# Macaron block: half-step MoE feed-forward, rotary biased attention, half-step MoE feed-forward

A Trainium2 kernel in raw Bass, and a series of changes to it. Each change is traced through the code, then its result is given.

The kernel carries 8 batches of 256 tokens through a mixture-of-experts feed-forward, an attention and a second feed-forward, each adding into the SBUF buffer `xres`. Each engine runs its own `prologue` and then `iteration` for every batch; PE does the matmuls and transposes into eight PSUM banks, Activation evaluates gelu and exp and takes high parts, VectorE does low parts, gating and maxima, Pool turns variances into reciprocal deviations and does bfloat16 splits, and SP moves data. A feed-forward call works through 16 units (8 experts by 2 token tiles), which fill `hid`, and 11 down-projection steps, which alternate between the two `psT` banks. Order between engines comes from semaphores that only count up, so each wait value is a constant, or a batch or call number times the increments per batch or call, plus an offset.

## The inputs

The reference program's inputs, by name, type and shape:

~~~text
L0_attn_x: float32 [8, 256, 128]
L0_attn_qkv_w: float32 [384, 128]
L0_attn_proj_w: float32 [128, 128]
L0_attn_proj_b: float32 [128]
L0_attn_slopes: float32 [16]
L0_ffn_router_w: float32 [128, 8]
L0_ffn_w1: float32 [8, 128, 352]
L0_ffn_v1: float32 [8, 128, 352]
L0_ffn_w2: float32 [8, 352, 128]
L0_ffn_bias: float32 [128]
~~~

## The kernel

This version passes the check below. Parts that the changes do not touch are left out, as marked.

~~~python
from contextlib import ExitStack
import concourse.bass as bass
from concourse import mybir
F32 = mybir.dt.float32
F32R = mybir.dt.float32r
BF16 = mybir.dt.bfloat16
U32 = mybir.dt.uint32
ALU = mybir.AluOpType
ACT = mybir.ActivationFunctionType
AX = mybir.AxisListType
B, N, D = 8, 256, 128
P = 128
TB = N // P
H, HD = 16, 8
E, F = 8, 352
UNITS = E * TB
FT = E * F
CH = FT // P
STEPS = CH // 2
EPS = 1e-5
VW = 32
PAIRS = [(0, 0), (1, 0), (2, 0), (0, 1), (1, 1), (0, 2)]
QK_ROWS = len(PAIRS) * HD
S_ROWS = QK_ROWS + 6
E_ROWS = S_ROWS + 2
ROUTE = 10
P1A = 8
M_AT, LN_AT, PV_AT, O_AT = 11, 3, 9, 12
XT_AT, V_AT, QK_AT = 4, 6, 7
LOOP = False
CQ, CK, CQR, CKR, CV, CP, CR, CEND = 0, 128, 256, 384, 512, 640, 768, 776
def macaron(nc, x, small_w, w1, v1, w2, ffn_bias, proj_b, slopes, ident, dist, dist_t, rope, expert_ids,
            far, ones_rows, out):
    ctx = ExitStack()
    with ctx:
        ctx.enter_context(nc.allow_low_precision(reason="exact splits"))
        def sb(name, shape, dt=F32):
            return ctx.enter_context(nc.sbuf_tensor(name, shape, dt))
        def sem(name):
            return ctx.enter_context(nc.semaphore(name))
# ... lines 41 to 82 left out
        gw = [sb(f"gw{w}", [P, 2, TB, E]) for w in range(2)]
        gate = [sb(f"gate{w}", [P, TB, E]) for w in range(2)]
        rc = sb("rc", [P, 2, N])
        lev = sb("lev", [P, 3, 2, N], BF16)
        qs, ks = sb("qs", [E_ROWS, H, N], BF16), sb("ks", [E_ROWS, H, N], BF16)
        vaug = sb("vaug", [P, TB, H, VW])
        mx = sb("mx", [P, TB, H])
        nm = sb("nm", [P, TB, H])
        ml = sb("ml", [H, 2, N], BF16)
        oT = sb("oT", [P, 2 * N])
        rsn = oT[:, :].rearrange("p (s n) -> p s n", s=2)
        far_v, far_l = rsn[0:H], lev[0:H]
        rden = sb("rden", [P, 2, 4 * TB * 2, 1])
        att = xn
        aT_hi, aT_lo = xT_hi[1], xT_lo[1]
        d_lev = nc.dram_tensor("d_lev", (2, 3, P, N), BF16, kind="Internal").ap()
        d_far = nc.dram_tensor("d_far", (3, 2, H, N), BF16, kind="Internal").ap()
        d_max = nc.dram_tensor("d_max", (2, H, N), BF16, kind="Internal").ap()
        def pb(name):
            return ctx.enter_context(nc.psum_tensor(name, [P, 512], F32))
        psA, psV, psY = pb("psA"), pb("psV"), pb("psY")
        psT = [pb("psT0"), pb("psT1")]
        psS = [pb("psS0"), pb("psS1")]
        psM = pb("psM")
        xin_landed, xrest_landed, small_landed, const_landed = (sem(n) for n in (
            "xin_landed", "xrest_landed", "small_landed", "const_landed"))
        up_landed = [sem(f"up_landed{e}") for e in range(E)]
        down_landed = sem("down_landed")
        wsm_hi_done, wsm_lo_done = sem("wsm_hi_done"), sem("wsm_lo_done")
        wup_hi_done, wup_lo_done = sem("wup_hi_done"), sem("wup_lo_done")
        wdn_hi_done, wdn_lo_done = sem("wdn_hi_done"), sem("wdn_lo_done")
        pool_const, near_done, far_val, far_step = sem("pool_const"), sem("near_done"), sem("far_val"), sem("far_step")
        far_out, rows_landed = sem("far_out"), sem("rows_landed")
        half_done = sem("half_done")
        a_full, v_full, gelu_done, hid_done = sem("a_full"), sem("v_full"), sem("gelu_done"), sem("hid_done")
        hT_full, hT_hi_done, hT_lo_done, down_done = sem("hT_full"), sem("hT_hi_done"), sem("hT_lo_done"), sem("down_done")
        yT_copied, y_full = sem("yT_copied"), sem("y_full")
        y_added, x2_done = sem("y_added"), sem("x2_done")
        LNS = ("f1", "at", "f2")
# ... lines 122 to 138 left out
        nm_done, mT_full, ml_hi, ml_done, ml_out, mrow_landed = (sem(n) for n in (
            "nm_done", "mT_full", "ml_hi", "ml_done", "ml_out", "mrow_landed"))
        s2_full, s2_biased, exp_done = sem("s2_full"), sem("s2_biased"), sem("exp_done")
        pv_full, oT_copied, o_full, rden_done, att_done = (sem(n) for n in (
            "pv_full", "oT_copied", "o_full", "rden_done", "att_done"))
        aT_full, aT_hi_done, aT_lo_done, proj_full = (sem(n) for n in ("aT_full", "aT_hi_done", "aT_lo_done", "proj_full"))
        stored = sem("stored")
        w1_v, v1_v = w1.rearrange("e d f -> d e f"), v1.rearrange("e d f -> d e f")
        w2_v = w2.rearrange("e f d -> (e f) d").rearrange("(c p) d -> p c d", p=P)
        out_v = out.rearrange("b (t p) d -> b p t d", p=P)
        block = ctx.enter_context(nc.Block())
        def iterations(eng, prologue, iteration):
            prologue()
            if LOOP:
                with eng.Fori(0, B - 2) as g:
                    iteration(g, True, True)
            else:
                for g in range(B - 2):
                    iteration(g, True, True)
            iteration(B - 2, True, False)
            iteration(B - 1, False, False)
        FIRST = (0, 0, True)
        def call_1(g):
            return g * 2 + 1, 1, False
        def call_2(g, more):
            return (g * 2 + 2, 0, False) if more else (g * 2 + 1, 1, False)
        @block.sync
        def _(sp):
            sp.dma_start(xres[:, 0:TB, :], x[0].rearrange("(t p) d -> p t d", p=P)).then_inc(xin_landed, 16)
            sp.dma_start(stage_sm, small_w).then_inc(small_landed, 16)
            sp.dma_start(idn[:, :], ident).then_inc(const_landed, 16)
            sp.dma_start(ids[:, :, :], expert_ids).then_inc(const_landed, 16)
            for e in range(E):
                sp.dma_start(stage_up[:, e, 0:F], w1_v[:, e, :]).then_inc(up_landed[e], 16)
                sp.dma_start(stage_up[:, e, F:2 * F], v1_v[:, e, :]).then_inc(up_landed[e], 16)
            sp.dma_start(stage_dn, w2_v).then_inc(down_landed, 16)
            sp.dma_start(xres[:, TB:, :], x[1:].rearrange("b (t p) d -> p (b t) d", p=P)).then_inc(xrest_landed, 16)
            sp.wait_ge(far_step, 5)
            sp.dma_start(d_far.rearrange("l s h n -> h l s n"), far_l).then_inc(far_out, 16)
            sp.wait_ge(far_out, 16)
            sp.dma_start(ks[QK_ROWS:QK_ROWS + 3, :, :], d_far[:, 0]).then_inc(rows_landed, 16)
            sp.dma_start(qs[QK_ROWS + 3:S_ROWS, :, :], d_far[:, 1]).then_inc(rows_landed, 16)
            def stack(b):
                sp.wait_ge(split_step, b * 5 + 5)
                for s in range(2):
                    sp.dma_start(d_lev[s].rearrange("l p n -> p l n"), lev[:, :, s, :]).then_inc(lev_out, 16)
                sp.wait_ge(lev_out, b * 32 + 32)
                for s, dst in ((0, qs), (1, ks)):
                    for t, pair in enumerate(PAIRS):
                        sp.dma_start(dst[t * HD:(t + 1) * HD, :, :],
                                     d_lev[s, pair[s]].rearrange("(d h) n -> d h n", h=H)).then_inc(stack_landed, 16)
            def prologue():
                stack(0)
            def iteration(g, more, more2):
                sp.wait_ge(ml_done, g + 1)
                sp.dma_start(d_max.rearrange("l h n -> h l n"), ml[:, :, :]).then_inc(ml_out, 16)
                sp.wait_ge(ml_out, g * 16 + 16)
                sp.dma_start(qs[S_ROWS:E_ROWS, :, :], d_max).then_inc(mrow_landed, 16)
                if more:
                    stack(g + 1)
                sp.wait_ge(y_added, call_2(g, more)[0] + 1)
                sp.dma_start(out_v[g], xres[:, bass.ds(g * TB, TB), :]).then_inc(stored, 16)
            iterations(sp, prologue, iteration)
            sp.wait_ge(stored, B * 16)
        @block.gpsimd
        def _(pool):
            nc.gpsimd.memset(mhalf[:, :], -0.5)
            nc.gpsimd.memset(one_row[:, :], 1.0)
            nc.gpsimd.memset(near[:, :, :], 0.0)
            nc.gpsimd.memset(vaug[:, :, :, :], 0.0).then_inc(far_val, 1)
            pool.wait_ge(far_val, 1)
            nc.gpsimd.memset(vaug[:, :, :, HD:HD + 1], 1.0).then_inc(half_done, 1)
            pool.wait_ge(pool_const, 96)
            def rstd_of(w, b):
                pool.wait_ge(mean_done[w], b * TB + TB)
                nc.gpsimd.tensor_scalar(veps[w][:, :], mv[w][:, :, 1], EPS, None, ALU.add).then_inc(eps_done[w], 1)
                pool.wait_ge(eps_done[w], b + 1)
                nc.gpsimd.tensor_tensor(rstd[w][:, :], veps[w][:, :], mhalf[:, :], ALU.pow).then_inc(rstd_done[w], 1)
            def split_qk(b):
                pool.wait_ge(cos_done, b + 1)
                pool.wait_ge(sin_done, b + 1)
                nc.gpsimd.tensor_tensor(rc[:, :, :], rc[:, :, :], rsn, ALU.add).then_inc(split_step, 1)
                pool.wait_ge(split_step, b * 5 + 1)
                nc.gpsimd.tensor_copy(lev[:, 0], rc[:, :, :]).then_inc(split_step, 1)
                pool.wait_ge(split_step, b * 5 + 2)
                nc.gpsimd.tensor_tensor(rc[:, :, :], rc[:, :, :], lev[:, 0], ALU.subtract).then_inc(split_step, 1)
                pool.wait_ge(split_step, b * 5 + 3)
                nc.gpsimd.tensor_copy(lev[:, 1], rc[:, :, :]).then_inc(split_step, 1)
                pool.wait_ge(split_step, b * 5 + 4)
                nc.gpsimd.tensor_tensor(lev[:, 2], rc[:, :, :], lev[:, 1], ALU.subtract).then_inc(split_step, 1)
            def prologue():
                rstd_of(0, 0)
                nc.gpsimd.tensor_scalar(half_bias[:, :], fbias[:, :], 0.5, None, ALU.mult).then_inc(half_done, 1)
                rstd_of(0, 1)
                for h in range(H):
                    nc.gpsimd.tensor_scalar(near[:, h + 1, :], dist_sb[:, :], slope_bc[:, h:h + 1], 8.0,
                                            ALU.mult, ALU.mult).then_inc(near_done, 1)
                    nc.gpsimd.tensor_scalar(near_t[:, h, :], dist_t_sb[:, :], slope_bc[:, h:h + 1], 8.0,
                                            ALU.mult, ALU.mult).then_inc(near_done, 1)
                nc.gpsimd.tensor_scalar(far_v, far_v, slope_col[:, :], 8.0, ALU.mult, ALU.mult).then_inc(far_step, 1)
                pool.wait_ge(far_step, 1)
                nc.gpsimd.tensor_copy(far_l[:, 0], far_v).then_inc(far_step, 1)
                pool.wait_ge(far_step, 2)
                nc.gpsimd.tensor_tensor(far_v, far_v, far_l[:, 0], ALU.subtract).then_inc(far_step, 1)
                pool.wait_ge(far_step, 3)
                nc.gpsimd.tensor_copy(far_l[:, 1], far_v).then_inc(far_step, 1)
                pool.wait_ge(far_step, 4)
                nc.gpsimd.tensor_tensor(far_l[:, 2], far_v, far_l[:, 1], ALU.subtract).then_inc(far_step, 1)
                pool.wait_ge(far_out, 16)
                rstd_of(1, 0)
                split_qk(0)
            def iteration(g, more, more2):
                if more2:
                    rstd_of(0, g + 2)
                rstd_of(2, g)
                if more:
                    rstd_of(1, g + 1)
                    split_qk(g + 1)
            iterations(pool, prologue, iteration)
        @block.scalar
        def _(act):
# ... lines 260 to 264 left out
            act.dma_start(far_v, far).then_inc(pool_const, 16)
            act.dma_start(rope_sb[:, :, :], rope).then_inc(const_landed, 16)
            act.dma_start(pb_row[:, :], proj_b.rearrange("(o d) -> o d", o=1)).then_inc(const_landed, 16)
            act.dma_start(qs[QK_ROWS:QK_ROWS + 3, :, :], ones_rows[0:3]).then_inc(rows_landed, 16)
            act.dma_start(ks[QK_ROWS + 3:E_ROWS, :, :], ones_rows[3:8]).then_inc(rows_landed, 16)
            copy, gelu, exp, ident_f = ACT.Copy, ACT.Gelu, ACT.Exp, ACT.Identity
            def xT_high(w, b):
                act.wait_ge(xT_full[w], b + 1)
                nc.scalar.activation(xT_hi[w][:, :], psM[:, 0:N], copy).then_inc(xT_hi_done[w], 1)
            def router_exp(r, b):
                act.wait_ge(nmx_done[r], b + 1)
                for t in range(TB):
                    nc.scalar.activation(ex[r][:, t, :], top[r][:, t, :], exp, bias=nmx[r][:, t:t + 1],
                                         accum_out=sm[r][:, t:t + 1]).then_inc(ex_done[r], 1)
            def gate_gelu(c, u):
                act.wait_ge(a_full, c[0] * UNITS + (u + 1))
                if u >= 2 or not c[2]:
                    act.wait_ge(hid_done, c[0] * UNITS + (u - 1))
                nc.scalar.activation(gel[:, u % 2, :], psA[:, 0:F], gelu).then_inc(gelu_done, 1)
            def hid_high(c, k):
                act.wait_ge(hT_full, c[0] * STEPS + (k + 1))
                s = (k + c[1]) % 2
                if k >= 2 or not c[2]:
                    act.wait_ge(down_done, c[0] * STEPS + (k - 1))
                nc.scalar.activation(hT_hi[:, s, :], psT[s][:, :], copy).then_inc(hT_hi_done, 1)
            def y_copy(c):
                act.wait_ge(down_done, c[0] * STEPS + STEPS)
                nc.scalar.activation(yT[:, :], psY[:, 0:N], ident_f, bias=half_bias[:, 0:1]).then_inc(yT_copied, 1)
            def values(b):
                act.wait_ge(v_psum, b + 1)
                nc.scalar.activation(vaug[:, :, :, 0:HD],
                                     psM[:, N:2 * N].rearrange("p (t h d) -> p t h d", t=TB, h=H), copy).then_inc(v_copied, 1)
            def max_high(b):
                act.wait_ge(mT_full, b + 1)
                nc.scalar.activation(ml[:, 0, :], psM[0:H, 0:N], copy).then_inc(ml_hi, 1)
            def attention_exp(b, j):
                act.wait_ge(s2_biased, b * 16 + (j + 1))
                hp, kt = j // 2, j % 2
                nc.scalar.activation(probs[:, kt, 2 * hp:2 * hp + 2, :],
                                     psS[j % 2][:, :].rearrange("p (h n) -> p h n", h=2), exp).then_inc(exp_done, 1)
            def oT_copy(b, half):
                act.wait_ge(pv_full, b * 2 + (half + 1))
                nc.scalar.activation(oT[:, :], psM[:, :], copy).then_inc(oT_copied, 1)
            def aT_high(b):
                act.wait_ge(aT_full, b + 1)
                nc.scalar.activation(aT_hi[:, :], psM[:, 0:N], copy).then_inc(aT_hi_done, 1)
            def prologue():
                act.wait_ge(small_landed, 16)
                nc.scalar.activation(wsm_hi[:, :], stage_sm, copy).then_inc(wsm_hi_done, 1)
                xT_high(0, 0)
                router_exp(0, 0)
                for e in range(E):
                    act.wait_ge(up_landed[e], 32)
                    nc.scalar.activation(wup_hi[:, e, :], stage_up[:, e, :], copy).then_inc(wup_hi_done, 1)
                    for u in (2 * e, 2 * e + 1):
                        gate_gelu(FIRST, u)
                act.wait_ge(down_landed, 16)
                nc.scalar.activation(wdn_hi[:, :, :], stage_dn, copy).then_inc(wdn_hi_done, 1)
                act.wait_ge(half_done, 2)
                for k in range(STEPS):
                    hid_high(FIRST, k)
                    if k == 3:
                        xT_high(0, 1)
                    if k == 5:
                        router_exp(0, 1)
                y_copy(FIRST)
                xT_high(1, 0)
                values(0)
            def iteration(g, more, more2):
                c1, c2 = call_1(g), call_2(g, more)
                for u in range(UNITS):
                    if more:
                        gate_gelu(c1, u)
                    if u == M_AT:
                        max_high(g)
                for j in range(16):
                    attention_exp(g, j)
                    if more and j % 2 == 0:
                        hid_high(c1, j // 2)
                    if more2 and j == LN_AT:
                        xT_high(0, g + 2)
                    if more2 and j == LN_AT + 3:
                        router_exp(0, g + 2)
                    if j == PV_AT:
                        oT_copy(g, 0)
                oT_copy(g, 1)
                if more:
                    hid_high(c1, 8)
                aT_high(g)
                if more:
                    hid_high(c1, 9)
                    hid_high(c1, 10)
                xT_high(2, g)
                if more:
                    y_copy(c1)
                router_exp(1, g)
                for u in range(UNITS):
                    gate_gelu(c2, u)
                    if more and u == XT_AT:
                        xT_high(1, g + 1)
                    if more and u == V_AT:
                        values(g + 1)
                for k in range(STEPS):
                    hid_high(c2, k)
                y_copy(c2)
            iterations(act, prologue, iteration)
        @block.vector
        def _(dve):
            def ln_stats(w, b):
                for t in range(TB):
                    nc.vector.bn_stats(bst[w][:, t, :], xres[:, b * TB + t, :]).then_inc(stats_done[w], 1)
                for t in range(TB):
                    dve.wait_ge(stats_done[w], b * TB + (t + 1))
                    nc.vector.bn_aggr(mv[w][:, t, :], bst[w][:, t, :]).then_inc(mean_done[w], 1)
            def ln_apply(w, b):
                dve.wait_ge(rstd_done[w], b + 1)
                for t in range(TB):
                    nc.vector.tensor_scalar(xn[:, t, :], xres[:, b * TB + t, :], mv[w][:, t, 0:1], rstd[w][:, t:t + 1],
                                            ALU.subtract, ALU.mult).then_inc(xn_done[w], 1)
            def xT_low(w, b):
                dve.wait_ge(xT_hi_done[w], b + 1)
                nc.vector.tensor_tensor(xT_lo[w][:, :], psM[:, 0:N], xT_hi[w][:, :].bitcast(F32), ALU.subtract).then_inc(
                    xT_lo_done[w], 1)
            def route_top(r, b):
                dve.wait_ge(logit_full[r], b + 1)
                for t in range(TB):
                    nc.vector.max(top[r][:, t, :], psM[:, N + 8 * t:N + 8 * t + 8]).then_inc(route[r], 1)
                dve.wait_ge(route[r], b * ROUTE + 2)
                nc.vector.tensor_scalar(nmx[r][:, :], top[r][:, :, 0], -1.0, None, ALU.mult).then_inc(nmx_done[r], 1)
                for t in range(TB):
                    nc.vector.max_index(ix[r][:, t, :], top[r][:, t, :], psM[:, N + 8 * t:N + 8 * t + 8]).then_inc(route[r], 1)
                dve.wait_ge(route[r], b * ROUTE + 4)
                nc.vector.tensor_copy(ixf[r][:, :, :], ix[r][:, :, 0:2]).then_inc(route[r], 1)
            def route_gate(r, b):
                dve.wait_ge(route[r], b * ROUTE + 5)
                nc.vector.tensor_tensor(eq[r][:, :, :, :], ids[:, None, :, :].broadcast_to([P, 2, TB, E]),
                                        ixf[r][:, :, :].rearrange("p t k -> p k t")[:, :, :, None].broadcast_to([P, 2, TB, E]),
                                        ALU.is_equal).then_inc(route[r], 1)
                dve.wait_ge(ex_done[r], b * TB + TB)
                nc.vector.tensor_scalar(sm[r][:, :], sm[r][:, :], 2.0, None, ALU.mult).then_inc(route[r], 1)
                dve.wait_ge(route[r], b * ROUTE + 7)
                nc.vector.reciprocal(rs[r][:, :], sm[r][:, :]).then_inc(route[r], 1)
                dve.wait_ge(route[r], b * ROUTE + 8)
                nc.vector.tensor_tensor(wts[r][:, :, :], ex[r][:, :, 0:2], rs[r][:, :, None].broadcast_to([P, TB, 2]),
                                        ALU.mult).then_inc(route[r], 1)
                dve.wait_ge(route[r], b * ROUTE + 9)
                nc.vector.tensor_tensor(gw[r][:, :, :, :], eq[r][:, :, :, :],
                                        wts[r][:, :, :].rearrange("p t k -> p k t")[:, :, :, None].broadcast_to([P, 2, TB, E]),
                                        ALU.mult).then_inc(route[r], 1)
                dve.wait_ge(route[r], b * ROUTE + 10)
                nc.vector.tensor_tensor(gate[r][:, :, :], gw[r][:, 0], gw[r][:, 1], ALU.add).then_inc(gate_done[r], 1)
            def gated(r, b, c, u):
                e, t = u // TB, u % TB
                if u == 0:
                    dve.wait_ge(gate_done[r], b + 1)
                    if not c[2]:
                        dve.wait_ge(hT_full, c[0] * STEPS)
                dve.wait_ge(gelu_done, c[0] * UNITS + (u + 1))
                dve.wait_ge(v_full, c[0] * UNITS + (u + 1))
                nc.vector.scalar_tensor_tensor(out=hid[:, t, e * F:(e + 1) * F], in0=psV[:, 0:F],
                                               scalar=gate[r][:, t, e:e + 1], in1=gel[:, u % 2, :],
                                               op0=ALU.mult, op1=ALU.mult).then_inc(hid_done, 1)
            def hid_low(c, k):
                dve.wait_ge(hT_hi_done, c[0] * STEPS + (k + 1))
                s = (k + c[1]) % 2
                nc.vector.tensor_tensor(hT_lo[:, s, :], psT[s][:, :], hT_hi[:, s, :].bitcast(F32), ALU.subtract).then_inc(
                    hT_lo_done, 1)
            def y_add(c, b):
                dve.wait_ge(y_full, c[0] + 1)
                nc.vector.tensor_tensor(xres[:, bass.ds(b * TB, TB), :], xres[:, bass.ds(b * TB, TB), :],
                                        psY[:, N:2 * N].rearrange("p (t d) -> p t d", t=TB), ALU.add).then_inc(y_added, 1)
            def rotate(b):
                dve.wait_ge(qk_full, b + 1)
                if not (isinstance(b, int) and b == 0):
                    dve.wait_ge(split_step, b * 5)
                nc.vector.tensor_tensor(rc[:, :, :], psM[:, :].rearrange("p (s n) -> p s n", s=2), rope_sb[:, 0:1, :].broadcast_to([P, 2, N]), ALU.mult
                                        ).then_inc(cos_done, 1)
            def rotate_2(b):
                dve.wait_ge(rot_full, b + 1)
                nc.vector.tensor_tensor(rsn, psM[:, :].rearrange("p (s n) -> p s n", s=2), rope_sb[:, 1:2, :].broadcast_to([P, 2, N]), ALU.mult
                                        ).then_inc(sin_done, 1)
            def row_max(b, i):
                qt, hp = i // 8, i % 8
                dve.wait_ge(s1_full, b * 16 + (i + 1))
                for j in range(2):
                    h = 2 * hp + j
                    bias = near[:, h + 1:H + 2:H - h, :] if qt == 0 else near[:, 0:h + 2:h + 1, :]
                    part = psS[i % 2][:, j * N:(j + 1) * N].rearrange("p (a n) -> p a n", a=TB)
                    nc.vector.tensor_tensor_reduce(out=part, in0=part, in1=bias,
                                                   scale=1.0, scalar=-3.0e38, op0=ALU.add, op1=ALU.max,
                                                   accum_out=mx[:, qt, h:h + 1]).then_inc(max_found, 1)
            def max_negate(b):
                dve.wait_ge(max_found, b * 32 + 32)
                nc.vector.tensor_scalar(nm[:, :, :], mx[:, :, :], -1.0, None, ALU.mult).then_inc(nm_done, 1)
            def max_low(b):
                dve.wait_ge(ml_hi, b + 1)
                nc.vector.tensor_tensor(ml[:, 1, :], psM[0:H, 0:N], ml[:, 0, :], ALU.subtract).then_inc(ml_done, 1)
            def near_bias(b, j):
                hp, kt = j // 2, j % 2
                dve.wait_ge(s2_full, b * 16 + (j + 1))
                part = psS[j % 2][:, :].rearrange("p (h n) -> p h n", h=2)[:, :, kt * P:(kt + 1) * P]
                nc.vector.tensor_tensor(part, part, near_t[:, 2 * hp:2 * hp + 2, :], ALU.add).then_inc(s2_biased, 1)
            def normalize(b, half):
                dve.wait_ge(o_full, b * 2 + (half + 1))
                nc.vector.reciprocal(rden[:, half], psM[:, :].rearrange("p (x v) -> p x v", v=VW)[:, :, HD:HD + 1]
                                     ).then_inc(rden_done, 1)
                dve.wait_ge(rden_done, b * 2 + (half + 1))
                for qt in range(TB):
                    o = psM[:, :].rearrange("p (a q j v) -> p a q j v", a=2, q=TB, j=4)[:, :, qt, :, 0:HD]
                    r = rden[:, half].rearrange("p (a q j) o -> p a q j o", a=2, q=TB)[:, :, qt, :, :].broadcast_to([P, 2, 4, HD])
                    nc.vector.tensor_tensor(att[:, qt, half * 64:(half + 1) * 64].rearrange("p (a j d) -> p a j d", a=2, j=4),
                                            o, r, ALU.mult).then_inc(att_done, 1)
            def aT_low(b):
                dve.wait_ge(aT_hi_done, b + 1)
                nc.vector.tensor_tensor(aT_lo[:, :], psM[:, 0:N], aT_hi[:, :].bitcast(F32), ALU.subtract).then_inc(aT_lo_done, 1)
            def attention_add(b):
                dve.wait_ge(proj_full, b + 1)
                nc.vector.tensor_tensor(xres[:, bass.ds(b * TB, TB), :], xres[:, bass.ds(b * TB, TB), :],
                                        psM[:, 0:N].rearrange("p (t d) -> p t d", t=TB), ALU.add).then_inc(x2_done, 1)
            def prologue():
                dve.wait_ge(xin_landed, 16)
                ln_stats(0, 0)
                ln_apply(0, 0)
                dve.wait_ge(wsm_hi_done, 1)
                nc.vector.tensor_tensor(wsm_lo[:, :], stage_sm, wsm_hi[:, :].bitcast(F32), ALU.subtract).then_inc(wsm_lo_done, 1)
                xT_low(0, 0)
                dve.wait_ge(const_landed, 64)
                route_top(0, 0)
                route_gate(0, 0)
                for e in range(E):
                    dve.wait_ge(wup_hi_done, e + 1)
                    nc.vector.tensor_tensor(wup_lo[:, e, :], stage_up[:, e, :], wup_hi[:, e, :].bitcast(F32), ALU.subtract
                                            ).then_inc(wup_lo_done, 1)
                    for u in (2 * e, 2 * e + 1):
                        gated(0, 0, FIRST, u)
                dve.wait_ge(xrest_landed, 16)
                ln_stats(0, 1)
                dve.wait_ge(wdn_hi_done, 1)
                nc.vector.tensor_tensor(wdn_lo[:, :, :], stage_dn, wdn_hi[:, :, :].bitcast(F32), ALU.subtract).then_inc(wdn_lo_done, 1)
                ln_apply(0, 1)
                for k in range(STEPS):
                    hid_low(FIRST, k)
                    if k == 3:
                        xT_low(0, 1)
                    if k == 4:
                        route_top(0, 1)
                    if k == 6:
                        route_gate(0, 1)
                y_add(FIRST, 0)
                dve.wait_ge(y_added, 1)
                ln_stats(1, 0)
                ln_apply(1, 0)
                xT_low(1, 0)
                rotate(0)
                dve.wait_ge(far_step, 5)
                rotate_2(0)
                dve.wait_ge(near_done, 2 * H)
                for i in range(P1A):
                    row_max(0, i)
            def iteration(g, more, more2):
                c1, c2 = call_1(g), call_2(g, more)
                for u in range(UNITS):
                    if more:
                        gated(0, g + 1, c1, u)
                    if u < 16 - P1A:
                        row_max(g, P1A + u)
                    if u == 16 - P1A:
                        max_negate(g)
# ... lines 533 to 549 left out
                if more:
                    hid_low(c1, 8)
                normalize(g, 1)
                aT_low(g)
                if more:
                    hid_low(c1, 9)
                attention_add(g)
                dve.wait_ge(x2_done, g + 1)
                ln_stats(2, g)
                if more:
                    hid_low(c1, 10)
                ln_apply(2, g)
                xT_low(2, g)
                route_top(1, g)
                if more:
                    y_add(c1, g + 1)
                route_gate(1, g)
                for u in range(UNITS):
                    gated(1, g, c2, u)
                    if more and u == 0:
                        dve.wait_ge(y_added, c1[0] + 1)
                        ln_stats(1, g + 1)
                    if more and u == 2:
                        ln_apply(1, g + 1)
                    if more and u == XT_AT:
                        xT_low(1, g + 1)
                    if more and u == QK_AT:
                        rotate(g + 1)
                    if more and u == QK_AT + 2:
                        rotate_2(g + 1)
                for k in range(STEPS):
# ... lines 581 to 586 left out
        def _(pe):
            def mm3(o, l_hi, l_lo, r_hi, r_lo, start=True, stop=True):
                nc.tensor.matmul(o, l_hi, r_hi, start=start, stop=False)
                nc.tensor.matmul(o, l_hi, r_lo, start=False, stop=False)
                return nc.tensor.matmul(o, l_lo, r_hi, start=False, stop=stop)
            def ln_T(w, b):
                pe.wait_ge(xn_done[w], b * TB + TB)
                for t in range(TB):
                    i = nc.tensor.transpose(psM[:, t * P:(t + 1) * P], xn[:, t, :], idn[:, :])
                i.then_inc(xT_full[w], 1)
            def logits(r, b):
                w = 2 * r
                pe.wait_ge(xT_lo_done[w], b + 1)
                for t in range(TB):
                    s = slice(t * P, (t + 1) * P)
                    i = mm3(psM[:, N + 8 * t:N + 8 * t + 8], xT_hi[w][:, s], xT_lo[w][:, s], wsm_hi[:, CR:CEND], wsm_lo[:, CR:CEND])
                i.then_inc(logit_full[r], 1)
            def up_gate(r, c, u):
                e, t, w = u // TB, u % TB, 2 * r
                if not (c[2] and u == 0):
                    pe.wait_ge(gelu_done, c[0] * UNITS + u)
                s = slice(t * P, (t + 1) * P)
                mm3(psA[:, 0:F], xT_hi[w][:, s], xT_lo[w][:, s], wup_hi[:, e, 0:F], wup_lo[:, e, 0:F]).then_inc(a_full, 1)
            def up_value(r, c, u):
                e, t, w = u // TB, u % TB, 2 * r
                if not (c[2] and u == 0):
                    pe.wait_ge(hid_done, c[0] * UNITS + u)
                s = slice(t * P, (t + 1) * P)
                mm3(psV[:, 0:F], xT_hi[w][:, s], xT_lo[w][:, s], wup_hi[:, e, F:2 * F], wup_lo[:, e, F:2 * F]).then_inc(v_full, 1)
            def down_T(c, k):
                units = min(UNITS, ((2 * k + 2) * P + F - 1) // F * TB)
                pe.wait_ge(hid_done, c[0] * UNITS + units)
                s = (k + c[1]) % 2
                if k >= 2 or not c[2]:
                    pe.wait_ge(hT_lo_done, c[0] * STEPS + (k - 1))
                for a in range(2):
                    for t in range(TB):
                        ch = 2 * k + a
                        i = nc.tensor.transpose(psT[s][:, (a * TB + t) * P:(a * TB + t + 1) * P],
                                                hid[:, t, ch * P:(ch + 1) * P], idn[:, :])
                i.then_inc(hT_full, 1)
            def down_mm(c, k):
                pe.wait_ge(hT_lo_done, c[0] * STEPS + (k + 1))
                if k == 0 and not c[2]:
                    pe.wait_ge(y_added, c[0])
                s = (k + c[1]) % 2
                for a in range(2):
                    ch = 2 * k + a
                    r_hi, r_lo = hT_hi[:, s, a * N:(a + 1) * N], hT_lo[:, s, a * N:(a + 1) * N]
                    nc.tensor.matmul(psY[:, 0:N], wdn_hi[:, ch, :], r_hi, start=(ch == 0), stop=False)
                    nc.tensor.matmul(psY[:, 0:N], wdn_hi[:, ch, :], r_lo, start=False, stop=False)
                    i = nc.tensor.matmul(psY[:, 0:N], wdn_lo[:, ch, :], r_hi, start=False, stop=(ch == CH - 1))
                i.then_inc(down_done, 1)
            def y_T(c):
                pe.wait_ge(yT_copied, c[0] + 1)
                for t in range(TB):
                    i = nc.tensor.transpose(psY[:, N + t * P:N + (t + 1) * P], yT[:, t * P:(t + 1) * P], idn[:, :])
                i.then_inc(y_full, 1)
            def value_mm(b):
                pe.wait_ge(xT_lo_done[1], b + 1)
                for t in range(TB):
                    s = slice(t * P, (t + 1) * P)
                    i = mm3(psM[:, N + t * P:N + (t + 1) * P], xT_hi[1][:, s], xT_lo[1][:, s],
                            wsm_hi[:, CV:CV + P], wsm_lo[:, CV:CV + P])
                i.then_inc(v_psum, 1)
            def qk_mm(first, full):
                for s in range(2):
                    c = slice(first + s * P, first + (s + 1) * P)
                    i = mm3(psM[:, s * N:(s + 1) * N], wsm_hi[:, c], wsm_lo[:, c], xT_hi[1][:, :], xT_lo[1][:, :])
                i.then_inc(full, 1)
            def qk(b):
                pe.wait_ge(v_copied, b + 1)
                qk_mm(CQ, qk_full)
            def rot(b):
                pe.wait_ge(cos_done, b + 1)
                qk_mm(CQR, rot_full)
            def scores_1(b, i):
                qt, hp = i // 8, i % 8
                if i == 0:
                    pe.wait_ge(stack_landed, b * (16 * 2 * len(PAIRS)) + 16 * 2 * len(PAIRS))
                    if not (isinstance(b, int) and b == 0):
                        pe.wait_ge(exp_done, b * 16)
                if i >= 2:
                    pe.wait_ge(max_found, b * 32 + 2 * (i - 1))
                for j in range(2):
                    h = 2 * hp + j
                    m = nc.tensor.matmul(psS[i % 2][:, j * N:(j + 1) * N], qs[0:S_ROWS, h, qt * P:(qt + 1) * P],
                                         ks[0:S_ROWS, h, :], start=True, stop=True)
                m.then_inc(s1_full, 1)
            def max_T(b):
                pe.wait_ge(nm_done, b + 1)
                pe.wait_ge(sin_done, b + 1)
                for t in range(TB):
                    i = nc.tensor.transpose(psM[0:H, t * P:(t + 1) * P], nm[:, t, :], idn[:, :])
                i.then_inc(mT_full, 1)
            def scores_2(b, j):
                hp, kt = j // 2, j % 2
                if j == 0:
                    pe.wait_ge(mrow_landed, b * 16 + 16)
                    pe.wait_ge(max_found, b * 32 + 32)
                if j >= 2:
                    pe.wait_ge(exp_done, b * 16 + (j - 1))
                for a in range(2):
                    h = 2 * hp + a
                    m = nc.tensor.matmul(psS[j % 2][:, a * N:(a + 1) * N], ks[0:E_ROWS, h, kt * P:(kt + 1) * P],
                                         qs[0:E_ROWS, h, :], start=True, stop=True)
                m.then_inc(s2_full, 1)
            def weighted_values(b, half):
                pe.wait_ge(exp_done, b * 16 + 8 * (half + 1))
                if half == 0:
                    pe.wait_ge(ml_done, b + 1)
# ... lines 698 to 707 left out
            def out_T(b, half):
                pe.wait_ge(oT_copied, b * 2 + (half + 1))
                for x4 in range(4):
                    m = nc.tensor.transpose(psM[:, x4 * P:(x4 + 1) * P], oT[:, x4 * P:(x4 + 1) * P], idn[:, :])
                m.then_inc(o_full, 1)
            def att_T(b):
                pe.wait_ge(att_done, b * 4 + 4)
                for t in range(TB):
                    m = nc.tensor.transpose(psM[:, t * P:(t + 1) * P], att[:, t, :], idn[:, :])
                m.then_inc(aT_full, 1)
            def project(b):
                pe.wait_ge(aT_lo_done, b + 1)
                for t in range(TB):
                    s, o = slice(t * P, (t + 1) * P), psM[:, t * P:(t + 1) * P]
                    mm3(o, aT_hi[:, s], aT_lo[:, s], wsm_hi[:, CP:CP + P], wsm_lo[:, CP:CP + P], stop=False)
                    m = nc.tensor.matmul(o, one_row[:, :], pb_row[:, :], start=False, stop=True)
                m.then_inc(proj_full, 1)
            def prologue():
                pe.wait_ge(const_landed, 64)
                ln_T(0, 0)
                pe.wait_ge(wsm_lo_done, 1)
                logits(0, 0)
                for u in range(UNITS):
                    if u % TB == 0:
                        pe.wait_ge(wup_lo_done, u // TB + 1)
                    up_gate(0, FIRST, u)
                    up_value(0, FIRST, u)
                pe.wait_ge(wdn_lo_done, 1)
                for k in range(STEPS):
                    down_T(FIRST, k)
                    if k >= 1:
                        down_mm(FIRST, k - 1)
                    if k == 2:
                        pe.wait_ge(gate_done[0], 1)
                        ln_T(0, 1)
                    if k == 4:
                        logits(0, 1)
                down_mm(FIRST, STEPS - 1)
                y_T(FIRST)
                pe.wait_ge(gate_done[0], 2)
                ln_T(1, 0)
                value_mm(0)
                qk(0)
                rot(0)
                pe.wait_ge(rows_landed, 64)
                for i in range(P1A):
                    scores_1(0, i)
            def iteration(g, more, more2):
                c1, c2 = call_1(g), call_2(g, more)
                for u in range(UNITS):
# ... lines 758 to 796 left out
                if more:
                    down_mm(c1, 10)
                pe.wait_ge(x2_done, g + 1)
                ln_T(2, g)
                if more:
# ... lines 802 to 842 left out
def kernel(L0_attn_x, L0_attn_qkv_w, L0_attn_proj_w, L0_attn_proj_b, L0_attn_slopes, L0_ffn_router_w, L0_ffn_w1,
# ... lines 844 to 860 left out
    args = [nc.dram_tensor(n, a.shape, mybir.dt.from_np(a.dtype), kind="ExternalInput").ap() for n, a in arrays.items()]
    out = nc.dram_tensor("out", (B, N, D), F32, kind="ExternalOutput").ap()
# ... lines 863 to 865 left out
~~~

## The check

Each version is built for the chip and then run in the instruction-level simulator with its race detector on. The run must end, and the outputs must be finite and agree with the reference within bounds. A version can fail by a data race (a PSUM bank conflict among them), a semaphore race, a deadlock, NaN or inf, wrong values, a read of memory that it has not written, or a refusal by the build. The simulator fills memory that was never written with NaN and refuses most reads of bytes that still belong to an earlier tile.

## Change 1, to the kernel above

~~~diff
--- before.py
+++ after.py
@@ -102,6 +102,7 @@
             return ctx.enter_context(nc.psum_tensor(name, [P, 512], F32))
         psA, psV, psY = pb("psA"), pb("psV"), pb("psY")
         psT = [pb("psT0"), pb("psT1")]
+        up_a, up_v = [psA, psT[0]], [psV, psT[1]]
         psS = [pb("psS0"), pb("psS1")]
         psM = pb("psM")
         xin_landed, xrest_landed, small_landed, const_landed = (sem(n) for n in (
@@ -147,14 +148,19 @@
         w2_v = w2.rearrange("e f d -> (e f) d").rearrange("(c p) d -> p c d", p=P)
         out_v = out.rearrange("b (t p) d -> b p t d", p=P)
         block = ctx.enter_context(nc.Block())
+        awaited = {}
+        def const_first(eng, const_sem, const, by_batch_sem, value):
+            if not isinstance(value, int):
+                register = awaited.setdefault(eng, None) or eng.alloc_register("awaited")
+                awaited[eng] = register
+                eng.reg_mov(register, value)
+                value = register
+            eng.wait_ge(const_sem, const)
+            eng.wait_ge(by_batch_sem, value)
         def iterations(eng, prologue, iteration):
             prologue()
-            if LOOP:
-                with eng.Fori(0, B - 2) as g:
-                    iteration(g, True, True)
-            else:
-                for g in range(B - 2):
-                    iteration(g, True, True)
+            with eng.Fori(0, B - 2) as g:
+                iteration(g, True, True)
             iteration(B - 2, True, False)
             iteration(B - 1, False, False)
         FIRST = (0, 0, True)
~~~

The `LOOP` branch in `iterations` is replaced by an unconditional `eng.Fori(0, B - 2)`, and the aliases `up_a` and `up_v` and the helper `const_first` are added without a caller. Two things are to be checked: whether every wait count and `xres` slice built from `g` is correct when `g` is a loop register, and whether the waits made once in each `prologue` still order the accesses inside the loop.

`call_1(g)` gives call number `g * 2 + 1` and `call_2` gives `g * 2 + 2` while `more` is true, `g * 2 + 1` in the last iteration. With call 0 in the prologue, trips 0 to 5 make calls 1 to 12, and the two iterations behind the loop make 13, 14 and 15. A call adds 16 to `hid_done` and 11 to `hT_full`, which is what `c[0] * UNITS` and `c[0] * STEPS` count. Apart from indices that Python unrolls, the printed branches that emit instructions test only `more`, `more2`, `c[2]` and `isinstance(b, int) and b == 0`. STEPS is odd, so `(k + c[1]) % 2` must flip per call; `c[1]` is 1 in every odd call and 0 in every even one. `rotate(g + 1)` emits its `split_step` wait at `b * 5`, right for every b from 1. `xres` is indexed by `b * TB + t` or `bass.ds(b * TB, TB)`. One body therefore fits all trips.

Ahead of the loops, `near_done` reaches 2 * 16 from the `near` and `near_t` writes, `rows_landed` reaches 64 from four DMAs, and `xrest_landed` 16 from one. No printed line lowers them or rewrites `near`, `near_t` or those rows, and the later writes of `xres` are VectorE's own. Each engine enters its loop behind its own waits, so they cover every trip.

Verdict: it passes the check.

Result: the version passed the check.

## Change 2, on top of change 1

~~~diff
--- before.py
+++ after.py
@@ -27,7 +27,6 @@
 P1A = 8
 M_AT, LN_AT, PV_AT, O_AT = 11, 3, 9, 12
 XT_AT, V_AT, QK_AT = 4, 6, 7
-LOOP = False
 CQ, CK, CQR, CKR, CV, CP, CR, CEND = 0, 128, 256, 384, 512, 640, 768, 776
 def macaron(nc, x, small_w, w1, v1, w2, ffn_bias, proj_b, slopes, ident, dist, dist_t, rope, expert_ids,
             far, ones_rows, out):
@@ -228,7 +227,7 @@
                 nc.gpsimd.tensor_copy(lev[:, 0], rc[:, :, :]).then_inc(split_step, 1)
                 pool.wait_ge(split_step, b * 5 + 2)
                 nc.gpsimd.tensor_tensor(rc[:, :, :], rc[:, :, :], lev[:, 0], ALU.subtract).then_inc(split_step, 1)
-                pool.wait_ge(split_step, b * 5 + 3)
+                const_first(pool, far_out, 16, split_step, b * 5 + 3)
                 nc.gpsimd.tensor_copy(lev[:, 1], rc[:, :, :]).then_inc(split_step, 1)
                 pool.wait_ge(split_step, b * 5 + 4)
                 nc.gpsimd.tensor_tensor(lev[:, 2], rc[:, :, :], lev[:, 1], ALU.subtract).then_inc(split_step, 1)
@@ -286,7 +285,7 @@
                 act.wait_ge(a_full, c[0] * UNITS + (u + 1))
                 if u >= 2 or not c[2]:
                     act.wait_ge(hid_done, c[0] * UNITS + (u - 1))
-                nc.scalar.activation(gel[:, u % 2, :], psA[:, 0:F], gelu).then_inc(gelu_done, 1)
+                nc.scalar.activation(gel[:, u % 2, :], up_a[u % 2][:, 0:F], gelu).then_inc(gelu_done, 1)
             def hid_high(c, k):
                 act.wait_ge(hT_full, c[0] * STEPS + (k + 1))
                 s = (k + c[1]) % 2
@@ -380,7 +379,7 @@
                 for t in range(TB):
                     nc.vector.bn_stats(bst[w][:, t, :], xres[:, b * TB + t, :]).then_inc(stats_done[w], 1)
                 for t in range(TB):
-                    dve.wait_ge(stats_done[w], b * TB + (t + 1))
+                    const_first(dve, xin_landed, 16, stats_done[w], b * TB + (t + 1))
                     nc.vector.bn_aggr(mv[w][:, t, :], bst[w][:, t, :]).then_inc(mean_done[w], 1)
             def ln_apply(w, b):
                 dve.wait_ge(rstd_done[w], b + 1)
@@ -392,7 +391,7 @@
                 nc.vector.tensor_tensor(xT_lo[w][:, :], psM[:, 0:N], xT_hi[w][:, :].bitcast(F32), ALU.subtract).then_inc(
                     xT_lo_done[w], 1)
             def route_top(r, b):
-                dve.wait_ge(logit_full[r], b + 1)
+                const_first(dve, const_landed, 64, logit_full[r], b + 1)
                 for t in range(TB):
                     nc.vector.max(top[r][:, t, :], psM[:, N + 8 * t:N + 8 * t + 8]).then_inc(route[r], 1)
                 dve.wait_ge(route[r], b * ROUTE + 2)
@@ -427,7 +426,7 @@
                         dve.wait_ge(hT_full, c[0] * STEPS)
                 dve.wait_ge(gelu_done, c[0] * UNITS + (u + 1))
                 dve.wait_ge(v_full, c[0] * UNITS + (u + 1))
-                nc.vector.scalar_tensor_tensor(out=hid[:, t, e * F:(e + 1) * F], in0=psV[:, 0:F],
+                nc.vector.scalar_tensor_tensor(out=hid[:, t, e * F:(e + 1) * F], in0=up_v[u % 2][:, 0:F],
                                                scalar=gate[r][:, t, e:e + 1], in1=gel[:, u % 2, :],
                                                op0=ALU.mult, op1=ALU.mult).then_inc(hid_done, 1)
             def hid_low(c, k):
@@ -451,7 +450,7 @@
                                         ).then_inc(sin_done, 1)
             def row_max(b, i):
                 qt, hp = i // 8, i % 8
-                dve.wait_ge(s1_full, b * 16 + (i + 1))
+                const_first(dve, near_done, 2 * H, s1_full, b * 16 + (i + 1))
                 for j in range(2):
                     h = 2 * hp + j
                     bias = near[:, h + 1:H + 2:H - h, :] if qt == 0 else near[:, 0:h + 2:h + 1, :]
@@ -494,7 +493,6 @@
                 dve.wait_ge(wsm_hi_done, 1)
                 nc.vector.tensor_tensor(wsm_lo[:, :], stage_sm, wsm_hi[:, :].bitcast(F32), ALU.subtract).then_inc(wsm_lo_done, 1)
                 xT_low(0, 0)
-                dve.wait_ge(const_landed, 64)
                 route_top(0, 0)
                 route_gate(0, 0)
                 for e in range(E):
@@ -524,7 +522,6 @@
                 rotate(0)
                 dve.wait_ge(far_step, 5)
                 rotate_2(0)
-                dve.wait_ge(near_done, 2 * H)
                 for i in range(P1A):
                     row_max(0, i)
             def iteration(g, more, more2):
@@ -560,7 +557,7 @@
                 if more:
                     hid_low(c1, 9)
                 attention_add(g)
-                dve.wait_ge(x2_done, g + 1)
+                const_first(dve, xin_landed, 16, x2_done, g + 1)
                 ln_stats(2, g)
                 if more:
                     hid_low(c1, 10)
@@ -573,7 +570,7 @@
                 for u in range(UNITS):
                     gated(1, g, c2, u)
                     if more and u == 0:
-                        dve.wait_ge(y_added, c1[0] + 1)
+                        const_first(dve, xin_landed, 16, y_added, c1[0] + 1)
                         ln_stats(1, g + 1)
                     if more and u == 2:
                         ln_apply(1, g + 1)
@@ -609,19 +606,21 @@
                 i.then_inc(logit_full[r], 1)
             def up_gate(r, c, u):
                 e, t, w = u // TB, u % TB, 2 * r
-                if not (c[2] and u == 0):
-                    pe.wait_ge(gelu_done, c[0] * UNITS + u)
+                if u == 1 and not c[2]:
+                    pe.wait_ge(hT_lo_done, c[0] * STEPS)
+                if u >= 2 or (u == 0 and not c[2]):
+                    pe.wait_ge(gelu_done, c[0] * UNITS + (u - 1))
                 s = slice(t * P, (t + 1) * P)
-                mm3(psA[:, 0:F], xT_hi[w][:, s], xT_lo[w][:, s], wup_hi[:, e, 0:F], wup_lo[:, e, 0:F]).then_inc(a_full, 1)
+                mm3(up_a[u % 2][:, 0:F], xT_hi[w][:, s], xT_lo[w][:, s], wup_hi[:, e, 0:F], wup_lo[:, e, 0:F]).then_inc(a_full, 1)
             def up_value(r, c, u):
                 e, t, w = u // TB, u % TB, 2 * r
-                if not (c[2] and u == 0):
-                    pe.wait_ge(hid_done, c[0] * UNITS + u)
+                if u >= 2 or (u == 0 and not c[2]):
+                    pe.wait_ge(hid_done, c[0] * UNITS + (u - 1))
                 s = slice(t * P, (t + 1) * P)
-                mm3(psV[:, 0:F], xT_hi[w][:, s], xT_lo[w][:, s], wup_hi[:, e, F:2 * F], wup_lo[:, e, F:2 * F]).then_inc(v_full, 1)
+                mm3(up_v[u % 2][:, 0:F], xT_hi[w][:, s], xT_lo[w][:, s], wup_hi[:, e, F:2 * F], wup_lo[:, e, F:2 * F]).then_inc(v_full, 1)
             def down_T(c, k):
-                units = min(UNITS, ((2 * k + 2) * P + F - 1) // F * TB)
-                pe.wait_ge(hid_done, c[0] * UNITS + units)
+                if k == 0:
+                    pe.wait_ge(hid_done, c[0] * UNITS + UNITS)
                 s = (k + c[1]) % 2
                 if k >= 2 or not c[2]:
                     pe.wait_ge(hT_lo_done, c[0] * STEPS + (k - 1))
~~~

Odd units of the up projections move to `psT[0]` and `psT[1]`, `down_T` waits on `hid_done` once, and several waits go through `const_first`. Two things are to be checked: whether each write to `up_a` and `up_v` follows the last read of that bank, including reads by `hid_low`, and whether the constants `route_top` and `row_max` depend on have landed before their first use.

`up_a[u % 2]` was last read by `gate_gelu` of unit u - 2, which brings `gelu_done` to `c[0] * UNITS + (u - 1)`, the value `up_gate` waits for. `gated` of unit u - 2 brings `hid_done` to the value `up_value` waits for. At `u == 0` of a later call both values name unit 14 of the previous call, the last even one. At `u == 1` the bank was last used by the down steps: `pe.wait_ge(hT_lo_done, c[0] * STEPS)` counts every earlier `hid_low`, each behind `hid_high`. That wait holds PE's queue, so `up_value` is covered wherever it is called after `up_gate`, as in the printed prologue. In return `down_T` at `k == 0` waits for all 16 `gated` reads, each behind its `gelu_done`. Every write follows the last read.

`const_landed` gets 16 from each of four DMAs: `ident`, `expert_ids`, `rope`, `proj_b`. `route_top(0, 0)` waits for 64, ahead of `route_gate`, which reads `ids`, and of `rotate`. `row_max(0, 0)` waits for `near_done` at 32 before the first read of `near`. The added waits on `xin_landed` and `far_out` repeat ones already passed in the prologues.

Verdict: it passes the check.

Result: the version passed the check.

## Change 3, on top of change 2

~~~diff
--- before.py
+++ after.py
@@ -215,7 +215,7 @@
             nc.gpsimd.memset(vaug[:, :, :, HD:HD + 1], 1.0).then_inc(half_done, 1)
             pool.wait_ge(pool_const, 96)
             def rstd_of(w, b):
-                pool.wait_ge(mean_done[w], b * TB + TB)
+                const_first(pool, half_done, 1, mean_done[w], b * TB + TB)
                 nc.gpsimd.tensor_scalar(veps[w][:, :], mv[w][:, :, 1], EPS, None, ALU.add).then_inc(eps_done[w], 1)
                 pool.wait_ge(eps_done[w], b + 1)
                 nc.gpsimd.tensor_tensor(rstd[w][:, :], veps[w][:, :], mhalf[:, :], ALU.pow).then_inc(rstd_done[w], 1)
@@ -223,7 +223,7 @@
                 pool.wait_ge(cos_done, b + 1)
                 pool.wait_ge(sin_done, b + 1)
                 nc.gpsimd.tensor_tensor(rc[:, :, :], rc[:, :, :], rsn, ALU.add).then_inc(split_step, 1)
-                pool.wait_ge(split_step, b * 5 + 1)
+                const_first(pool, far_out, 16, split_step, b * 5 + 1)
                 nc.gpsimd.tensor_copy(lev[:, 0], rc[:, :, :]).then_inc(split_step, 1)
                 pool.wait_ge(split_step, b * 5 + 2)
                 nc.gpsimd.tensor_tensor(rc[:, :, :], rc[:, :, :], lev[:, 0], ALU.subtract).then_inc(split_step, 1)
@@ -450,7 +450,7 @@
                                         ).then_inc(sin_done, 1)
             def row_max(b, i):
                 qt, hp = i // 8, i % 8
-                const_first(dve, near_done, 2 * H, s1_full, b * 16 + (i + 1))
+                dve.wait_ge(s1_full, b * 16 + (i + 1))
                 for j in range(2):
                     h = 2 * hp + j
                     bias = near[:, h + 1:H + 2:H - h, :] if qt == 0 else near[:, 0:h + 2:h + 1, :]
@@ -493,6 +493,7 @@
                 dve.wait_ge(wsm_hi_done, 1)
                 nc.vector.tensor_tensor(wsm_lo[:, :], stage_sm, wsm_hi[:, :].bitcast(F32), ALU.subtract).then_inc(wsm_lo_done, 1)
                 xT_low(0, 0)
+                dve.wait_ge(const_landed, 64)
                 route_top(0, 0)
                 route_gate(0, 0)
                 for e in range(E):
~~~

`rstd_of` now also waits on `half_done`, `split_qk` waits on `far_out` two steps earlier too, `row_max` waits on `s1_full` alone, and the prologue waits on `const_landed`. Two things are to be checked: whether `half_done` at 1 implies that `mhalf` is written, and whether the pool's writes of `near` and `near_t` are ordered before `row_max` and `near_bias` read them.

Pool issues the memset of `mhalf` first and the memset of `vaug[:, :, :, HD:HD + 1]`, which brings `half_done` to 1, last. The Trainium skill's GPSIMD page states that each core takes up an instruction only after its share of the one before, and that an instruction completes once all eight cores have signalled. A count of 1 therefore implies that `mhalf` is written on all partitions. The second increment, by `half_bias`, comes after `rstd_of(0, 0)` on the same queue, so the first wait can only be met by that memset. The wait never blocks later.

The memset of `near` and the 32 Pool instructions that write `near` and `near_t` precede the five `far_step` instructions. VectorE's prologue keeps `dve.wait_ge(far_step, 5)` ahead of `rotate_2(0)` and the first `row_max`. By the same completion rule the fifth increment means that all eight cores have finished those writes, although the `far_step` instructions touch only 16 partitions: by that page idle cores still send a dummy request. `near_bias` runs later on that queue, and no printed line rewrites either buffer. The earlier `far_out` wait in `split_qk` repeats `pool.wait_ge(far_out, 16)` of Pool's prologue, and `const_landed` reaches 64 from four DMAs.

Verdict: it passes the check.

Result: the version passed the check.

## Change 4, to the kernel above

~~~diff
--- before.py
+++ after.py
@@ -497,7 +497,7 @@
                                             ).then_inc(wup_lo_done, 1)
                     for u in (2 * e, 2 * e + 1):
                         gated(0, 0, FIRST, u)
-                dve.wait_ge(xrest_landed, 16)
+                dve.wait_ge(xin_landed, 32)
                 ln_stats(0, 1)
                 dve.wait_ge(wdn_hi_done, 1)
                 nc.vector.tensor_tensor(wdn_lo[:, :, :], stage_dn, wdn_hi[:, :, :].bitcast(F32), ALU.subtract).then_inc(wdn_lo_done, 1)
~~~

In the vector engine's prologue, the wait before `ln_stats(0, 1)` becomes `xin_landed` at 32 in place of `xrest_landed` at 16. Two things are to be checked: whether the DMAs that increment `xin_landed` bring it to 32, and whether the load of `xres[:, TB:, :]` is ordered before `ln_stats(0, 1)` reads it.

One printed instruction increments `xin_landed`: the load of `xres[:, 0:TB, :]`, by 16. The load of `xres[:, TB:, :]` ends in `.then_inc(xrest_landed, 16)`. The count stops at 16, and `dve.wait_ge(xin_landed, 32)` holds VectorE before `ln_stats(0, 1)`.

The other engines then stop in turn. Pool's `rstd_of(0, 1)` waits for `mean_done[0]` at 1 * 2 + 2 = 4 and has the 2 of `ln_stats(0, 0)`. It never reaches the `far_step` instructions, so SP stays at `sp.wait_ge(far_step, 5)`. VectorE never writes `wdn_lo`, so PE stays at `pe.wait_ge(wdn_lo_done, 1)` ahead of `down_T(FIRST, 0)`. `hT_full` stays 0, and Activation's `hid_high(FIRST, 0)` waits for 1. Nothing that any engine still has to issue adds to `xin_landed`, so the standstill is final.

The load of `xres[:, TB:, :]` is issued before SP's `far_step` wait and does land, but the semaphore it raises is waited on by no printed line. `ln_stats(0, 1)` never runs, so no unordered read takes place; the kernel simply does not end.

Verdict: it deadlocks.

Result: the version deadlocked.

~~~text
DeadlockException: Deadlock detected!
simulate(): machine quiescent with 31 timeline(s) still parked — deadlock:
  core 0 I-2385: parked on SemWait { wait: SyncWait { sync_type: semaphore, id: 100, ant_name: Some("xin_landed"), wait_mode: sem_ge_imm, wait_value: Some(32), wait_reg: None }, receive_overhead_ns: 7 }
  core 0 I-2386: parked on DeviceAcquire { device: Engine { engine: DVE, component: WAIT_STAGE }, role: OTHER, parts: DeviceParts { mask: 65535, mode: 0 } }
  core 0 I-2388: parked on DeviceAcquire { device: Engine { engine: DVE, component: WAIT_STAGE }, role: OTHER, parts: DeviceParts { mask: 65535, mode: 0 } }
  core 0 I-2390: parked on DeviceAcquire { device: Engine { engine: DVE, component: WAIT_STAGE }, role: OTHER, parts: DeviceParts { mask: 65535, mode: 0 } }
[cut]
~~~
